# Two image blocks: depthwise convolution, selective scan and FP8 feed-forward

A Trainium2 kernel in raw Bass, and a series of changes to it. Each change is traced through the code, then its result is given.

The kernel loops over images with `Fori` on all five engines, and each image passes through two layers of layer norm, input projection, 3x3 convolution, a selective scan in both directions, gating, output projection and an FP8 feed-forward. The scan runs in three chunks of 768 positions for each direction and 48 steps per chunk. The tensor engine writes product groups into two alternating PSUM slots of 1536 columns, and each group is released by the engine that drains it through a `taken` count. The sync engine loads weights and images, moves the split `hi`, `mid` and `lo` parts, and stores results. Two plain semaphores, `once` and `prepared`, order the setup, and semaphores wrapped in `Tick` order the image loop; each `Tick` has a fixed number of counts per image, and waits ask for `img * per + k`.

## The inputs

The reference program's inputs, by name, type and shape:

~~~text
x: float32 [16, 48, 48, 96]
L0_conv_in_proj_w: float32 [384, 96]
L0_conv_conv_w: float32 [3, 3, 1, 192]
L0_conv_conv_b: float32 [192]
L0_conv_x_proj_w: float32 [4, 38, 192]
L0_conv_dt_proj_w: float32 [4, 192, 6]
L0_conv_dt_proj_b: float32 [4, 192]
L0_conv_A_log: float32 [4, 192, 16]
L0_conv_Ds: float32 [4, 192]
L0_conv_out_proj_w: float32 [96, 192]
L0_conv_e1_w: float32 [384, 192]
L0_conv_e1_b: float32 [384]
L0_conv_bn1_g: float32 [384]
L0_conv_bn1_b: float32 [384]
L0_conv_bn1_m: float32 [384]
L0_conv_bn1_v: float32 [384]
L0_conv_e2_w: float32 [3, 3, 1, 384]
L0_conv_e2_b: float32 [384]
L0_conv_bn2_g: float32 [384]
L0_conv_bn2_b: float32 [384]
L0_conv_bn2_m: float32 [384]
L0_conv_bn2_v: float32 [384]
L0_conv_e3_w: float32 [96, 384]
L0_conv_e3_b: float32 [96]
L0_conv_se1_w: float32 [48, 96]
L0_conv_se1_b: float32 [48]
L0_conv_se2_w: float32 [96, 48]
L0_conv_se2_b: float32 [96]
L0_ffn_W1: float32 [384, 96]
L0_ffn_b1: float32 [384]
L0_ffn_W2: float32 [96, 384]
L0_ffn_b2: float32 [96]
L1_conv_in_proj_w: float32 [384, 96]
L1_conv_conv_w: float32 [192, 1, 3, 3]
L1_conv_conv_b: float32 [192]
L1_conv_x_proj_weight: float32 [4, 38, 192]
L1_conv_dt_projs_weight: float32 [4, 192, 6]
L1_conv_dt_projs_bias: float32 [4, 192]
L1_conv_A_logs: float32 [768, 16]
L1_conv_Ds: float32 [768]
L1_conv_out_norm_w: float32 [192]
L1_conv_out_norm_b: float32 [192]
L1_conv_out_proj_w: float32 [96, 192]
L1_ffn_W1: float32 [384, 96]
L1_ffn_b1: float32 [384]
L1_ffn_W2: float32 [96, 384]
L1_ffn_b2: float32 [96]
~~~

## The kernel

This version passes the check below. Parts that the changes do not touch are left out, as marked.

~~~python
from contextlib import ExitStack
import concourse.bass as bass
from concourse import mybir
import numpy as np
ALU = mybir.AluOpType
ACT = mybir.ActivationFunctionType
F32, BF16, F16, F8 = mybir.dt.float32, mybir.dt.bfloat16, mybir.dt.float16, mybir.dt.float8e5
ds = bass.ds
H = W = 48
L = H * W
C = 96
D = 192
N = 16
R = 6
HID = 4 * C
P0, P1 = 128, D - 128
PW = W + 2
PAD = PW * PW
HALF = L // 2
PIECES = ((0, 512), (512, 512), (1024, HALF - 1024))
CH = 16 * W
CHUNKS = L // CH
HC = CH // 2
STEPS = 3 * N
RING = 8
CRING = 3
YLAG = 2
BLK = L // 128
MODEL = "L0", "L1"
W_COLS = {}
# ... lines 31 to 52 left out
NW = _columns()
NF = 2 * (HID + 3 * C)
class Tick:
    def __init__(self, handle, per):
        self.sem, self.per, self.made = handle, per, 0
    def inc(self, ins, times=1, by=1):
        self.made += times * by
        ins.then_inc(self.sem, by)
    def at(self, img, k):
        assert 0 < k <= self.per, (self.sem, k)
        return img * self.per + k
GROUPS = []
def _groups():
    def both(name, eng):
        for h in (0, 1):
            GROUPS.append((f"{name} {h}", eng))
# ... lines 69 to 91 left out
G_AT = {name: i for i, (name, _) in enumerate(GROUPS)}
assert len(G_AT) == len(GROUPS)
def _rank(name):
    i = G_AT[name]
    eng = GROUPS[i][1]
    return eng, sum(e == eng for _, e in GROUPS[:i + 1])
def program(nc, x_in, w_in, f_in, s_in, x_out):
    NB = x_in.shape[0]
    ctx = ExitStack()
    with ctx:
        def sb(name, shape, dt=F32):
            return ctx.enter_context(nc.sbuf_tensor(name, shape, dt))
        def tick(name, per):
            t = Tick(ctx.enter_context(nc.semaphore(name)), per)
            ticks.append(t)
            return t
        ticks = []
        Wt = sb("Wt", [128, NW])
        S = sb("S", [96, STEPS * 128], BF16)
        wq1 = sb("wq1", [C, 2 * HID], F8)
        wq2 = sb("wq2", [128, 2 * 3 * C], F8)
        bq8 = sb("bq8", [128, 8], F8)
        bq = sb("bq", [128, 8])
        A = sb("A", [128, 4 * STEPS])
        bns = sb("bns", [128, 6])
        bnb = sb("bnb", [128, 6])
        dsum = sb("dsum", [128, 4])
        small = sb("small", [128, 8])
        xs = sb("xs", [C, L])
        z0, z1 = sb("z0", [128, L]), sb("z1", [P1, L])
        u0, uz = sb("u0", [128, L]), sb("uz", [128, L])
        ys = sb("ys", [128, 3, L])
        xio = sb("xio", [128, BLK, C])
        carry = sb("carry", [128, STEPS])
        arena = sb("arena", [128, 21000])
        def area(at, n, p=128):
            return arena[0:p, at:at + n]
        delta = area(0, 3 * CH).rearrange("p (t c) -> p t c", t=3)
        du = area(3 * CH, 3 * CH).rearrange("p (t c) -> p t c", t=3)
        decay = area(6 * CH, 2 * CH).rearrange("p (b c) -> p b c", b=2)
        csb = area(8 * CH, CRING * CH).rearrange("p (b c) -> p b c", b=CRING)
# ... lines 133 to 162 left out
        ps = ctx.enter_context(nc.psum_tensor("ps", [128, 8 * 512], F32))
# ... lines 164 to 166 left out
        BANKS = ((0, 512), (512, CH - 512))
        def w(name, p=128, lo_=0, a=0, n=None):
            c0, size = W_COLS[name]
            return Wt[lo_:lo_ + p, c0 + a:c0 + a + (size if n is None else n)]
        def gps(name, p=128, n=HALF):
            base = (G_AT[name] % 2) * 1536
            return ps[0:p, base:base + n]
        def img_view(ap):
            return ap.rearrange("p (h w) -> p h w", w=W)
        def col_view(ap):
            return ap.rearrange("p (h w) -> p w h", w=W)
        def inner(padded, half):
            v = padded.rearrange("p (h w) -> p h w", w=PW)
            return v[:, 1 + 24 * half:25 + 24 * half, 1:1 + W]
        def tap(padded, k):
            v = padded.rearrange("p (h w) -> p h w", w=PW)
            return v[:, k // 3:k // 3 + H, k % 3:k % 3 + W]
        NG = len(GROUPS)
        once = ctx.enter_context(nc.semaphore("weights_in"))
        prepared = ctx.enter_context(nc.semaphore("weights_prepared"))
        x_loaded = tick("x_loaded", 16)
        out_stored = tick("out_stored", 16)
        grp_ready = tick("group_ready", NG)
        taken = {e: tick(f"group_taken_{e}", sum(g[1] == e for g in GROUPS)) for e in ("act", "dve")}
        ln_square = tick("ln_square", 8)
        ln_rec = tick("ln_reciprocal", 8)
        ln_norm = tick("ln_normed", 8)
        pads_zero = tick("pads_zeroed", 3)
        conv_tap = tick("conv_tap", 2 * 18 + 27)
        u_ready = tick("u_ready", 6)
        t2_ready = tick("t2_ready", 3)
        hidden = tick("hidden_ready", 12)
        xp_ready = tick("xproj_ready", 12)
        hi_ready = tick("hi_ready", 12)
        dts_ready = tick("dts_ready", 12)
        res_ready = tick("residue_ready", 12)
# ... lines 203 to 222 left out
        yzb_in = tick("y_bottom_moved", 32)
        merged = tick("y_merge_step", 4 + 2 + 4 + 6)
        ysq_ready = tick("y_squared", 4)
        y_rec = tick("y_reciprocal", 2)
        hid_bias = tick("hidden_biased", 12)
        o_bias = tick("ffn_out_biased", 4)
        se_sum = tick("se_sum", 1)
        x_ready = tick("x_updated", 5)
        block = ctx.enter_context(nc.Block())
        def took(eng, img, name):
            e, k = _rank(name)
            eng.wait_ge(taken[e].sem, taken[e].at(img, k))
        def take(ins, name):
            taken[_rank(name)[0]].inc(ins)
        def group(eng, img, name):
            eng.wait_ge(grp_ready.sem, grp_ready.at(img, G_AT[name] + 1))
        saves = STEPS // RING
        @block.sync
        def _(sp):
            sp.dma_start(Wt[:, :], w_in).then_inc(once, 16)
            sp.dma_start(S[:, :], s_in).then_inc(once, 16)
            sp.dma_start(fw, f_in).then_inc(once, 16)
            with sp.Fori(0, NB) as img:
                x_loaded.inc(sp.dma_start(xio[:, :, :], x_in[ds(img, 1), :, :].rearrange(
                    "o (t p) c -> p (o t) c", p=128)), by=16)
                for l in (0, 1):
                    for q in (0, 1):
                        with sp.Fori(0, CHUNKS) as ch:
                            k = (2 * l + q) * CHUNKS + 1
                            sp.wait_ge(hi_ready.sem, hi_ready.at(img, k) + ch)
                            sp.wait_ge(mid_ready.sem, mid_ready.at(img, k) + ch)
                            sp.wait_ge(lo_ready.sem, lo_ready.at(img, k) + ch)
                            for i, part in enumerate((hi, mid, lo)):
                                for j, dst in enumerate((partB, partC)):
                                    parts_in.inc(sp.dma_start(dst[32 * i:32 * i + 32, :],
                                                              part[32 * j:32 * j + 32, :]), times=CHUNKS, by=16)
                    sp.wait_ge(y_out.sem, y_out.at(img, 18 * (l + 1)))
                    yzb_in.inc(sp.dma_start(yzb, ys[64:128, 2, :]), by=16)
                took(sp, img, "store 1")
                out_stored.inc(sp.dma_start(x_out[ds(img, 1), :, :].rearrange("o (t p) c -> p (o t) c", p=128),
                                            xio[:, :, :]), by=16)
                sp.wait_ge(out_stored.sem, out_stored.at(img, 16))
        @block.tensor
        def _(pe):
            pe.wait_ge(once, 48)
            pe.wait_ge(prepared, 14)
            def products(name, img, jobs, p, free_of=2):
                g = G_AT[name]
                if g >= 2:
                    took(pe, img, GROUPS[g - 2][0])
                out = gps(name, p)
                for a, n in PIECES:
                    for j, (lhsT, rhs) in enumerate(jobs):
                        last = pe.matmul(out[:, a:a + n], lhsT, rhs[:, a:a + n], start=(j == 0),
                                         stop=(j == len(jobs) - 1))
                grp_ready.inc(last)
            def halves(ap, h):
                return ap[:, h * HALF:(h + 1) * HALF]
            def layernorm(img, i):
                for h in (0, 1):
                    products(f"mean {i} {h}", img, [(w("mean96", C), halves(xs[:, :], h))], C)
                for h in (0, 1):
                    pe.wait_ge(ln_square.sem, ln_square.at(img, 2 * i + h + 1))
                    products(f"var {i} {h}", img, [(w("mean96", C), halves(sq, h))], C)
            with pe.Fori(0, NB) as img:
                pe.wait_ge(x_loaded.sem, x_loaded.at(img, 16))
                for h in (0, 1):
                    for t in range(BLK // 2):
                        last = pe.transpose(gps(f"load {h}", C)[:, 128 * t:128 * t + 128],
                                            xio[:, BLK // 2 * h + t, :], w("ident"))
                    grp_ready.inc(last)
                for l in (0, 1):
                    if l == 0:
                        took(pe, img, "load 1")
                    else:
                        pe.wait_ge(x_ready.sem, x_ready.at(img, 3))
                    layernorm(img, 2 * l)
                    for m in range(4):
                        for h in (0, 1):
                            if m == 0:
                                pe.wait_ge(ln_norm.sem, ln_norm.at(img, 4 * l + h + 1))
                            mp = 64 if m == 3 else 128
                            products(f"in {l} {m} {h}", img,
                                     [(w(MODEL[l] + "in", C, 0, 128 * m, mp), halves(xn, h))], mp)
                    pe.wait_ge(u_ready.sem, u_ready.at(img, 3 * l + 3))
                    took(pe, img, f"in {l} 3 1")
                    for q in (0, 1):
                        lq = MODEL[l] + str(q)
                        first = (2 * l + q) * CHUNKS
                        with pe.Fori(0, CHUNKS) as ch:
                            off = pe.snap(ch * CH if q == 0 else ch * -CH + (CHUNKS - 1) * CH)
                            cols = pe.snap(ch * (CH // H) if q == 0 else ch * -(CH // H) + (CHUNKS - 1) * (CH // H))
                            for j in (0, 1):
                                o = ps[0:76, 512 * j:512 * j + HC]
                                pe.matmul(o, w(lq + "xa"), u0[:, ds(off + j * HC, HC)], start=True, stop=False)
                                pe.matmul(o, w(lq + "xb"), col_view(u0[:, :])[:, ds(cols + j * (HC // H), HC // H), :],
                                          start=False, stop=False)
                                last = pe.matmul(o, w(lq + "xz"), uz[:, ds(off + j * HC, HC)], start=False,
                                                 stop=True)
                            xp_ready.inc(last, times=CHUNKS)
                            pe.wait_ge(dts_ready.sem, dts_ready.at(img, first + 1) + ch)
                            for t in range(3):
                                for j in (0, 1):
# ... lines 326 to 328 left out
                            dtp_ready.inc(last, times=CHUNKS)
                            pe.wait_ge(parts_in.sem, parts_in.at(img, 96 * (first + 1)) + ch * 96)
                            pe.wait_ge(relu_ready.sem, relu_ready.at(img, first + 1) + ch)
                            pe.wait_ge(lo_ready.sem, lo_ready.at(img, first + 1) + ch)
                            base = pe.snap(img * (12 * STEPS) + first * STEPS + ch * STEPS)
                            for s in range(STEPS + YLAG):
# ... lines 335 to 349 left out
                                if r >= 0:
                                    t, n_ = divmod(r, N)
                                    if n_ == 0 and t:
                                        pe.wait_ge(y_out.sem, img * y_out.per + (3 * first + t) + ch * 3)
                                    if n_ == 0 and q:
                                        for a, n in BANKS:
# ... lines 356 to 362 left out
                                    y_added.inc(last, times=CHUNKS)
                            pe.wait_ge(y_out.sem, img * y_out.per + (3 * first + 3) + ch * 3)
                    pe.wait_ge(y_out.sem, y_out.at(img, 18 * (l + 1)))
                    if l == 1:
                        pe.wait_ge(merged.sem, merged.at(img, 10))
                        for h in (0, 1):
                            products(f"mean y {h}", img, [(w("mean192"), halves(ys[:, 0, :], h)),
                                                          (w("mean192", P1), halves(ys[0:P1, 2, :], h))], 128)
                        for h in (0, 1):
                            pe.wait_ge(ysq_ready.sem, ysq_ready.at(img, 2 * h + 2))
                            products(f"var y {h}", img, [(w("mean192"), halves(ysq, h)),
                                                         (w("mean192", P1), halves(ysq1, h))], 128)
                    pe.wait_ge(merged.sem, merged.at(img, 6 if l == 0 else 16))
                    for h in (0, 1):
                        products(f"out {l} {h}", img, [(w(MODEL[l] + "out0"), halves(ys[:, 0, :], h)),
                                                       (w(MODEL[l] + "out1", P1), halves(ys[0:P1, 2, :], h))], C)
                    if l == 0:
# ... lines 380 to 389 left out
                        took(pe, img, "e3 0")
                        grp_ready.inc(pe.matmul(gps("se1", C // 2, 1), w("se1", C), small[0:C, 2:3], start=True,
                                                stop=True))
                        took(pe, img, "se1")
                        grp_ready.inc(pe.matmul(gps("se2", C, 1), w("se2", C // 2), small[0:C // 2, 3:4], start=True,
                                                stop=True))
                    if l == 0:
                        pe.wait_ge(x_ready.sem, x_ready.at(img, 1))
                    else:
                        took(pe, img, "out 1 1")
                    layernorm(img, 2 * l + 1)
                    for m in range(3):
                        for h in (0, 1):
                            if m == 0:
                                pe.wait_ge(ln_norm.sem, ln_norm.at(img, 4 * l + 2 + h + 1))
                            products(f"w1 {l} {m} {h}", img,
                                     [(wq1[:, HID * l + 128 * m:HID * l + 128 * m + 128], halves(xn8, h))], 128)
                    for h in (0, 1):
                        pe.wait_ge(hidden.sem, hidden.at(img, 6 * l + 5 + h))
                        products(f"w2 {l} {h}", img,
                                 [(wq2[:, (3 * l + m) * C:(3 * l + m + 1) * C], halves(h8[:, m, :], h))
                                  for m in range(3)], C)
                pe.wait_ge(x_ready.sem, x_ready.at(img, 5))
                for h in (0, 1):
                    g = G_AT[f"store {h}"]
                    took(pe, img, GROUPS[g - 2][0])
                    for t in range(BLK // 2):
                        last = pe.transpose(gps(f"store {h}")[:, 128 * t:128 * t + C],
                                            xs[:, h * HALF + 128 * t:h * HALF + 128 * t + 128],
                                            w("ident", C, 0, 0, C))
                    grp_ready.inc(last)
                for h in (0, 1):
                    took(pe, img, f"store {h}")
        @block.scalar
        def _(act):
            act.wait_ge(once, 48)
            act.wait_ge(prepared, 2)
            act.activation(A[:, :], w("alog"), ACT.Exp).then_inc(prepared, 1)
            act.activation(bns[:, :], w("bnv"), ACT.Sqrt, bias=small[:, 1:2]).then_inc(prepared, 1)
            act.wait_ge(prepared, 14)
            def halves(ap, h):
                return ap[:, h * HALF:(h + 1) * HALF]
            def layernorm(img, i):
                for h in (0, 1):
                    took(act, img, f"mean {i} {h}")
                    ln_square.inc(act.activation(halves(sq, h), halves(xm, h), ACT.Square))
                for h in (0, 1):
                    group(act, img, f"var {i} {h}")
                    take(act.activation(halves(rs[0:C, :], h), gps(f"var {i} {h}", C), ACT.Sqrt,
                                        bias=small[0:C, i % 2:i % 2 + 1]), f"var {i} {h}")
            with act.Fori(0, NB) as img:
# ... lines 441 to 443 left out
                for l in (0, 1):
# ... lines 445 to 463 left out
                    for q in (0, 1):
                        lq = MODEL[l] + str(q)
                        first = (2 * l + q) * CHUNKS
                        with act.Fori(0, CHUNKS) as ch:
                            off = act.snap(ch * CH if q == 0 else ch * -CH + (CHUNKS - 1) * CH)
                            def at(tick_):
                                return tick_.at(img, first + 1) + ch
# ... lines 471 to 481 left out
                            for t in range(3):
                                abs_ready.inc(act.activation(
                                    soft[:, t, :].rearrange("p (j c) -> p j c", j=2),
                                    ps[:, 1024 + 1024 * t:2048 + 1024 * t].rearrange("p (j c) -> p j c", j=2)[:, :, 0:HC],
                                    ACT.Abs, bias=w(lq + "dtb", 128, 0, t, 1)), times=CHUNKS)
                            act.wait_ge(abs_ready.sem, abs_ready.at(img, 3 * first + 3) + ch * 3)
                            exp_ready.inc(act.activation(soft, soft, ACT.Exp, scale=-1.0), times=CHUNKS)
                            act.wait_ge(exp_ready.sem, at(exp_ready))
# ... lines 490 to 492 left out
                            def take_y(t):
                                act.wait_ge(y_added.sem, base + N * (t + 1))
                                y_out.inc(act.activation(ys[:, t, ds(off, CH)], yps, ACT.Copy),
                                          times=CHUNKS)
# ... lines 497 to 546 left out
                    for h in (0, 1):
                        group(act, img, f"w2 {l} {h}")
                        take(act.activation(halves(o16, h), gps(f"w2 {l} {h}", C), ACT.Copy), f"w2 {l} {h}")
                for h in (0, 1):
                    group(act, img, f"store {h}")
                    take(act.activation(xio[:, BLK // 2 * h:BLK // 2 * (h + 1), :],
                                        gps(f"store {h}").rearrange("p (t c) -> p t c", c=128)[:, :, 0:C], ACT.Copy),
                         f"store {h}")
        @block.vector
        def _(ve):
            ve.memset(small[:, 0:1], 1e-6).then_inc(prepared, 1)
            ve.memset(small[:, 1:2], 1e-5).then_inc(prepared, 1)
            ve.wait_ge(once, 48)
            ve.wait_ge(prepared, 4)
            ve.tensor_scalar(A[:, :], A[:, :], -1.0, None, ALU.mult).then_inc(prepared, 1)
            ve.reciprocal(bns[:, :], bns[:, :]).then_inc(prepared, 1)
            ve.wait_ge(prepared, 6)
            ve.tensor_tensor(bns[:, :], bns[:, :], w("bng"), ALU.mult).then_inc(prepared, 1)
            ve.tensor_tensor(bnb[:, :], w("bncb"), w("bnm"), ALU.subtract).then_inc(prepared, 1)
            ve.wait_ge(prepared, 8)
            ve.tensor_tensor(bnb[:, :], bnb[:, :], bns[:, :], ALU.mult).then_inc(prepared, 1)
            ve.wait_ge(prepared, 9)
            ve.tensor_tensor(bnb[:, :], bnb[:, :], w("bnb"), ALU.add).then_inc(prepared, 1)
            for l in (0, 1):
                for k, name in enumerate(("ds0", "ds1")):
                    last = ve.reduce_sum(dsum[:, 2 * l + k:2 * l + k + 1], w(MODEL[l] + name),
                                         axis=mybir.AxisListType.X)
            last.then_inc(prepared, 1)
            ve.tensor_copy(wq1[:, :], fw[0:C, 0:2 * HID], saturate=False)
            ve.tensor_copy(wq2[:, :], fw[:, 2 * HID:NF], saturate=False).then_inc(prepared, 1)
            for l in (0, 1):
                ve.tensor_copy(bq8[:, 4 * l:4 * l + 3], w(MODEL[l] + "b1"), saturate=False)
                last = ve.tensor_copy(bq8[:, 4 * l + 3:4 * l + 4], w(MODEL[l] + "b2"), saturate=False)
            last.then_inc(prepared, 1)
            ve.wait_ge(prepared, 13)
            ve.tensor_copy(bq[:, :], bq8[:, :]).then_inc(prepared, 1)
            ve.wait_ge(prepared, 14)
            def halves(ap, h):
                return ap[:, h * HALF:(h + 1) * HALF]
            def layernorm(img, i, out):
                for h in (0, 1):
                    name = f"mean {i} {h}"
                    group(ve, img, name)
                    take(ve.tensor_tensor(halves(xm, h), halves(xs[:, :], h), gps(name, C), ALU.subtract), name)
                for h in (0, 1):
                    took(ve, img, f"var {i} {h}")
                    ln_rec.inc(ve.reciprocal(halves(rs[0:C, :], h), halves(rs[0:C, :], h)))
                for h in (0, 1):
                    ve.wait_ge(ln_rec.sem, ln_rec.at(img, 2 * i + h + 1))
                    kw = {"saturate": False} if i % 2 else {}
                    ln_norm.inc(ve.tensor_tensor(halves(out, h), halves(xm, h), halves(rs[0:C, :], h), ALU.mult, **kw))
            def conv(img, done, tiles):
                n = len(tiles)
                for k in range(9):
                    for i, (src, wt, bias, dst) in enumerate(tiles):
                        if k:
                            ve.wait_ge(conv_tap.sem, conv_tap.at(img, done + n * (k - 1) + i + 1))
                            ins = ve.scalar_tensor_tensor(out=img_view(dst), in0=tap(src, k), scalar=wt[:, k:k + 1],
                                                          in1=img_view(dst), op0=ALU.mult, op1=ALU.add)
                        elif bias is None:
                            ins = ve.tensor_scalar(img_view(dst), tap(src, k), wt[:, k:k + 1], None, ALU.mult)
                        else:
                            ins = ve.tensor_scalar(img_view(dst), tap(src, k), wt[:, k:k + 1], bias, ALU.mult, ALU.add)
                        conv_tap.inc(ins)
            with ve.Fori(0, NB) as img:
                for l in (0, 1):
                    if l == 0:
                        took(ve, img, "load 1")
                    layernorm(img, 2 * l, xn)
                    took(ve, img, f"in {l} 1 1")
                    conv(img, 45 * l, [(pad[0], w(MODEL[l] + "cw0"), w(MODEL[l] + "cb0"), acc[0]),
                                       (pad[1], w(MODEL[l] + "cwz"), w(MODEL[l] + "cbz"), acc[1])])
                    for q in (0, 1):
                        lq = MODEL[l] + str(q)
                        first = (2 * l + q) * CHUNKS
                        carried = (2 * l + q) * (1 + CHUNKS * saves) + 1
                        carry_ready.inc(ve.memset(carry[:, :], 0.0))
                        with ve.Fori(0, CHUNKS) as ch:
                            off = ve.snap(ch * CH if q == 0 else ch * -CH + (CHUNKS - 1) * CH)
                            cols = ve.snap(ch * (CH // H) if q == 0 else ch * -(CH // H) + (CHUNKS - 1) * (CH // H))
                            def at(tick_):
                                return tick_.at(img, first + 1) + ch
                            ve.wait_ge(carry_ready.sem, carry_ready.at(img, carried) + ch * saves)
                            ve.wait_ge(hi_ready.sem, at(hi_ready))
                            xp = ps[:, 0:1024].rearrange("p (j c) -> p j c", j=2)[:, :, 0:HC]
                            res_ready.inc(ve.tensor_tensor(res[0:64, :].rearrange("p (j c) -> p j c", j=2), xp[0:64],
                                                           hi[0:64, :].rearrange("p (j c) -> p j c", j=2),
                                                           ALU.subtract), times=CHUNKS)
                            ve.wait_ge(mid_ready.sem, at(mid_ready))
                            lo_ready.inc(ve.tensor_tensor(lo[0:64, :], res[0:64, :], mid[0:64, :], ALU.subtract),
                                         times=CHUNKS)
                            ve.wait_ge(dtp_ready.sem, at(dtp_ready))
                            for t in range(3):
                                ve.wait_ge(abs_ready.sem, abs_ready.at(img, 3 * first + t + 1) + ch * 3)
                                last = ve.tensor_scalar(delta[:, t, :].rearrange("p (j c) -> p j c", j=2), ps[
                                    :, 1024 + 1024 * t:2048 + 1024 * t].rearrange("p (j c) -> p j c", j=2)[:, :, 0:HC],
# ... lines 643 to 656 left out
                            def order(ap):
                                return ap if q == 0 else ap[:, ::-1]
                            end = CH - 1 if q == 0 else 0
                            for s in range(STEPS):
# ... lines 661 to 668 left out
                                if s >= RING and s % RING == 0:
                                    ve.wait_ge(carry_ready.sem, carry_ready.at(img, carried) + s // RING + ch * saves)
                                h_ready.inc(ve.tensor_tensor_scan(order(hbuf[:, s % RING, :]), order(decay[:, s % 2, :]),
                                                                  order(drive[s % 2]), carry[:, s:s + 1], ALU.mult,
# ... lines 673 to 681 left out
                    if l == 0 or True:
# ... lines 683 to 685 left out
                        merged.inc(ve.tensor_tensor(img_view(y1), img_view(y1), col_view(yzb), ALU.add))
                        ve.wait_ge(merged.sem, merged.at(img, m0 + 1))
                        merged.inc(ve.scalar_tensor_tensor(out=y0, in0=u0[:, :], scalar=dsum[:, 2 * l:2 * l + 1],
                                                           in1=y0, op0=ALU.mult, op1=ALU.add))
                        ve.wait_ge(merged.sem, merged.at(img, m0 + 2))
                        merged.inc(ve.scalar_tensor_tensor(out=y1, in0=uz[0:P1, :],
                                                           scalar=dsum[0:P1, 2 * l + 1:2 * l + 2],
                                                           in1=y1, op0=ALU.mult, op1=ALU.add))
                        m0 += 4
                    if l == 1:
                        ve.wait_ge(merged.sem, merged.at(img, m0))
                        for h in (0, 1):
                            name = f"mean y {h}"
# ... lines 699 to 707 left out
                        for k, y in enumerate((y0, y1)):
                            ve.wait_ge(merged.sem, merged.at(img, m0 + k + 1))
                            p = (128, P1)[k]
                            merged.inc(ve.tensor_scalar(y, y, w(f"onw{k}", p), w(f"onb{k}", p), ALU.mult, ALU.add))
                        m0 += 4
                    for k, (y, z) in enumerate(((y0, z0), (y1, z1))):
                        ve.wait_ge(merged.sem, merged.at(img, m0 - 1 + k))
                        merged.inc(ve.tensor_tensor(y, y, z[:, :], ALU.mult))
                    for h in (0, 1):
# ... lines 717 to 719 left out
                    if l == 0:
                        took(ve, img, "e1 2 1")
                        conv(img, 18, [(tpad[m], w("e2w", 128, 0, 9 * m, 9), None, t2[m]) for m in range(3)])
                        took(ve, img, "e3 1")
                        se_sum.inc(ve.tensor_tensor(small[0:C, 2:3], small[0:C, 5:6], small[0:C, 6:7], ALU.add))
                        took(ve, img, "se2")
                        took(ve, img, "out 0 1")
                        x_ready.inc(ve.scalar_tensor_tensor(out=xs[:, :], in0=tt, scalar=small[0:C, 4:5],
                                                            in1=xs[:, :], op0=ALU.mult, op1=ALU.add))
                    layernorm(img, 2 * l + 1, xn8)
                    for m in range(3):
                        for h in (0, 1):
                            took(ve, img, f"w1 {l} {m} {h}")
                            hid_bias.inc(ve.tensor_scalar(halves(h16b[:, m, :], h), halves(h16[:, m, :], h),
                                                          bq[:, 4 * l + m:4 * l + m + 1], None, ALU.add))
                            ve.wait_ge(hid_bias.sem, hid_bias.at(img, 6 * l + 2 * m + h + 1))
                            hidden.inc(ve.tensor_scalar(halves(h8[:, m, :], h), halves(h16b[:, m, :], h), 0.0, None,
                                                        ALU.max, saturate=False))
                    for h in (0, 1):
                        took(ve, img, f"w2 {l} {h}")
                        o_bias.inc(ve.tensor_scalar(halves(o16b, h), halves(o16, h), bq[0:C, 4 * l + 3:4 * l + 4],
                                                    None, ALU.add))
                        ve.wait_ge(o_bias.sem, o_bias.at(img, 2 * l + h + 1))
                        x_ready.inc(ve.tensor_tensor(halves(xs[:, :], h), halves(xs[:, :], h), halves(o16b, h),
                                                     ALU.add))
                    ve.wait_ge(x_ready.sem, x_ready.at(img, 3 + 2 * l))
        @block.gpsimd
        def _(pool):
            with pool.Fori(0, NB) as img:
                for l in (0, 1):
                    if l == 0:
                        group(pool, img, "load 1")
                    else:
                        pool.wait_ge(x_ready.sem, x_ready.at(img, 3))
                    pads_zero.inc(pool.memset(area(4 * L, 2 * PAD), 0.0))
                    for q in (0, 1):
                        first = (2 * l + q) * CHUNKS
                        with pool.Fori(0, CHUNKS) as ch:
                            base = pool.snap(img * (12 * STEPS) + first * STEPS + ch * STEPS)
                            for s in range(STEPS):
                                pool.wait_ge(csb_ready.sem, base + (s + 1))
                                if s >= CRING:
                                    pool.wait_ge(y_added.sem, base + (s - CRING + 1))
                                pool.wait_ge(h_ready.sem, base + (s + 1))
                                g_ready.inc(pool.tensor_tensor(gbuf[:, s % CRING, :], hbuf[:, s % RING, :],
                                                               csb[:, s % CRING, :], ALU.mult), times=CHUNKS)
                    if l == 0:
                        pool.wait_ge(merged.sem, merged.at(img, 6))
                        pads_zero.inc(pool.memset(area(0, 3 * PAD), 0.0))
    for t in ticks:
        assert t.made == t.per, (t.sem, t.made, t.per)
def _pack(inp):
    out = np.zeros((128, NW), np.float32)
    def put(name, a, row=0):
        a = np.asarray(a, np.float32)
        if a.ndim == 1:
            a = a[:, None]
        c0, size = W_COLS[name]
        assert a.shape[1] <= size, (name, a.shape)
        out[row:row + a.shape[0], c0:c0 + a.shape[1]] = a
    def tiles(a, n=3):
        a = a.reshape(n, 128, -1)
        return a.transpose(1, 0, 2).reshape(128, -1)
# ... lines 783 to 869 left out
def kernel(**inputs):
# ... lines 871 to 876 left out
    aps = {k: nc.dram_tensor(f"in_{k}", a.shape, mybir.dt.from_np(a.dtype), kind="ExternalInput").ap()
           for k, a in arrays.items()}
    out = nc.dram_tensor("out_0", arrays["x"].shape, F32, kind="ExternalOutput").ap()
# ... lines 880 to 883 left out
~~~

## The check

Each version is built for the chip and then run in the instruction-level simulator with its race detector on. The run must end, and the outputs must be finite and agree with the reference within bounds. A version can fail by a data race (a PSUM bank conflict among them), a semaphore race, a deadlock, NaN or inf, wrong values, a read of memory that it has not written, or a refusal by the build. The simulator fills memory that was never written with NaN and refuses most reads of bytes that still belong to an earlier tile.

## Change 1, to the kernel above

~~~diff
--- before.py
+++ after.py
@@ -304,14 +304,14 @@
                             mp = 64 if m == 3 else 128
                             products(f"in {l} {m} {h}", img,
                                      [(w(MODEL[l] + "in", C, 0, 128 * m, mp), halves(xn, h))], mp)
-                    pe.wait_ge(u_ready.sem, u_ready.at(img, 3 * l + 3))
-                    took(pe, img, f"in {l} 3 1")
                     for q in (0, 1):
                         lq = MODEL[l] + str(q)
                         first = (2 * l + q) * CHUNKS
                         with pe.Fori(0, CHUNKS) as ch:
                             off = pe.snap(ch * CH if q == 0 else ch * -CH + (CHUNKS - 1) * CH)
                             cols = pe.snap(ch * (CH // H) if q == 0 else ch * -(CH // H) + (CHUNKS - 1) * (CH // H))
+                            pe.wait_ge(u_ready.sem, u_ready.at(img, 3 * l + 3))
+                            took(pe, img, f"in {l} 3 1")
                             for j in (0, 1):
                                 o = ps[0:76, 512 * j:512 * j + HC]
                                 pe.matmul(o, w(lq + "xa"), u0[:, ds(off + j * HC, HC)], start=True, stop=False)
~~~

The tensor engine's waits on `u_ready` and on the release of `in {l} 3 1` move from before the `q` loop to the start of each chunk iteration. Two things are to be checked: whether every matmul reading `u0` or `uz` still follows the `u_ready` count for its layer, and whether the chunk's first write to `ps[0:76, ...]` still follows the release of the `in` groups' banks.

`tick("u_ready", 6)` gives six counts per image, so `u_ready.at(img, 3 * l + 3)` asks for `img * 6 + 3` in layer 0 and `img * 6 + 6` in layer 1. Between the old place and the new one stand only Python names, the `Fori` header and the snaps of `off` and `cols`. With `CHUNKS` = 2304 / 768 = 3 and two values of `q`, the wait runs six times per layer, each time ahead of the matmuls on `u0`, `col_view(u0[:, :])` and `uz`. The count only rises, so the five repeats pass. Every read follows the count.

`gps` alternates two slots, at columns 0 and 1536. Each call of `products` has waited for the release of its `GROUPS[g - 2]`, so after `in {l} 3 1` only `in {l} 3 0` and `in {l} 3 1` can still be open. `both` lists two halves under one engine and `_rank` counts per engine, so the release of half 1 includes half 0. `took` stands before the chunk's first write, to columns 0:384 and 512:896, so the `in` groups' banks are free.

Verdict: it passes the check.

Result: the version passed the check.

## Change 2, to the kernel above

This one passes the check and is taken as given; some later changes start from it.

~~~diff
--- before.py
+++ after.py
@@ -234,6 +234,14 @@
             eng.wait_ge(taken[e].sem, taken[e].at(img, k))
         def take(ins, name):
             taken[_rank(name)[0]].inc(ins)
+        def wait_apart(eng, *waits):
+            waits = [(sem, eng.snap(value)) for sem, value in waits]
+            eng.wait_ge(prepared, 14)
+            for sem, value in waits:
+                eng.wait_ge(sem, value)
+        def taken_at(img, name):
+            e, k = _rank(name)
+            return taken[e].sem, taken[e].at(img, k)
         def group(eng, img, name):
             eng.wait_ge(grp_ready.sem, grp_ready.at(img, G_AT[name] + 1))
         saves = STEPS // RING
@@ -732,7 +740,7 @@
                             took(ve, img, f"w1 {l} {m} {h}")
                             hid_bias.inc(ve.tensor_scalar(halves(h16b[:, m, :], h), halves(h16[:, m, :], h),
                                                           bq[:, 4 * l + m:4 * l + m + 1], None, ALU.add))
-                            ve.wait_ge(hid_bias.sem, hid_bias.at(img, 6 * l + 2 * m + h + 1))
+                            wait_apart(ve, (hid_bias.sem, hid_bias.at(img, 6 * l + 2 * m + h + 1)))
                             hidden.inc(ve.tensor_scalar(halves(h8[:, m, :], h), halves(h16b[:, m, :], h), 0.0, None,
                                                         ALU.max, saturate=False))
                     for h in (0, 1):
~~~

## Change 3, on top of change 2

~~~diff
--- before.py
+++ after.py
@@ -249,16 +249,15 @@
         def _(sp):
             sp.dma_start(Wt[:, :], w_in).then_inc(once, 16)
             sp.dma_start(S[:, :], s_in).then_inc(once, 16)
-            sp.dma_start(fw, f_in).then_inc(once, 16)
+            sp.dma_start(fw, f_in).then_inc(out_stored.sem, 16)
             with sp.Fori(0, NB) as img:
+                sp.wait_ge(out_stored.sem, img * 16 + 16)
                 x_loaded.inc(sp.dma_start(xio[:, :, :], x_in[ds(img, 1), :, :].rearrange(
                     "o (t p) c -> p (o t) c", p=128)), by=16)
                 for l in (0, 1):
                     for q in (0, 1):
                         with sp.Fori(0, CHUNKS) as ch:
                             k = (2 * l + q) * CHUNKS + 1
-                            sp.wait_ge(hi_ready.sem, hi_ready.at(img, k) + ch)
-                            sp.wait_ge(mid_ready.sem, mid_ready.at(img, k) + ch)
                             sp.wait_ge(lo_ready.sem, lo_ready.at(img, k) + ch)
                             for i, part in enumerate((hi, mid, lo)):
                                 for j, dst in enumerate((partB, partC)):
@@ -269,14 +268,16 @@
                 took(sp, img, "store 1")
                 out_stored.inc(sp.dma_start(x_out[ds(img, 1), :, :].rearrange("o (t p) c -> p (o t) c", p=128),
                                             xio[:, :, :]), by=16)
-                sp.wait_ge(out_stored.sem, out_stored.at(img, 16))
+            sp.wait_ge(out_stored.sem, NB * 16 + 16)
         @block.tensor
         def _(pe):
-            pe.wait_ge(once, 48)
+            pe.wait_ge(once, 32)
             pe.wait_ge(prepared, 14)
-            def products(name, img, jobs, p, free_of=2):
+            def products(name, img, jobs, p, apart=None):
                 g = G_AT[name]
-                if g >= 2:
+                if apart is not None:
+                    wait_apart(pe, taken_at(img, GROUPS[g - 2][0]), *apart)
+                elif g >= 2:
                     took(pe, img, GROUPS[g - 2][0])
                 out = gps(name, p)
                 for a, n in PIECES:
@@ -312,8 +313,6 @@
                             mp = 64 if m == 3 else 128
                             products(f"in {l} {m} {h}", img,
                                      [(w(MODEL[l] + "in", C, 0, 128 * m, mp), halves(xn, h))], mp)
-                    pe.wait_ge(u_ready.sem, u_ready.at(img, 3 * l + 3))
-                    took(pe, img, f"in {l} 3 1")
                     for q in (0, 1):
                         lq = MODEL[l] + str(q)
                         first = (2 * l + q) * CHUNKS
@@ -430,7 +429,7 @@
                     took(pe, img, f"store {h}")
         @block.scalar
         def _(act):
-            act.wait_ge(once, 48)
+            act.wait_ge(once, 32)
             act.wait_ge(prepared, 2)
             act.activation(A[:, :], w("alog"), ACT.Exp).then_inc(prepared, 1)
             act.activation(bns[:, :], w("bnv"), ACT.Sqrt, bias=small[:, 1:2]).then_inc(prepared, 1)
@@ -564,7 +563,8 @@
         def _(ve):
             ve.memset(small[:, 0:1], 1e-6).then_inc(prepared, 1)
             ve.memset(small[:, 1:2], 1e-5).then_inc(prepared, 1)
-            ve.wait_ge(once, 48)
+            ve.wait_ge(once, 32)
+            ve.wait_ge(out_stored.sem, 16)
             ve.wait_ge(prepared, 4)
             ve.tensor_scalar(A[:, :], A[:, :], -1.0, None, ALU.mult).then_inc(prepared, 1)
             ve.reciprocal(bns[:, :], bns[:, :]).then_inc(prepared, 1)
@@ -600,7 +600,7 @@
                     took(ve, img, f"var {i} {h}")
                     ln_rec.inc(ve.reciprocal(halves(rs[0:C, :], h), halves(rs[0:C, :], h)))
                 for h in (0, 1):
-                    ve.wait_ge(ln_rec.sem, ln_rec.at(img, 2 * i + h + 1))
+                    wait_apart(ve, (ln_rec.sem, ln_rec.at(img, 2 * i + h + 1)))
                     kw = {"saturate": False} if i % 2 else {}
                     ln_norm.inc(ve.tensor_tensor(halves(out, h), halves(xm, h), halves(rs[0:C, :], h), ALU.mult, **kw))
             def conv(img, done, tiles):
@@ -756,9 +756,9 @@
             with pool.Fori(0, NB) as img:
                 for l in (0, 1):
                     if l == 0:
-                        group(pool, img, "load 1")
+                        wait_apart(pool, (grp_ready.sem, grp_ready.at(img, G_AT["load 1"] + 1)))
                     else:
-                        pool.wait_ge(x_ready.sem, x_ready.at(img, 3))
+                        wait_apart(pool, (x_ready.sem, x_ready.at(img, 3)))
                     pads_zero.inc(pool.memset(area(4 * L, 2 * PAD), 0.0))
                     for q in (0, 1):
                         first = (2 * l + q) * CHUNKS
@@ -772,7 +772,7 @@
                                 g_ready.inc(pool.tensor_tensor(gbuf[:, s % CRING, :], hbuf[:, s % RING, :],
                                                                csb[:, s % CRING, :], ALU.mult), times=CHUNKS)
                     if l == 0:
-                        pool.wait_ge(merged.sem, merged.at(img, 6))
+                        wait_apart(pool, (merged.sem, merged.at(img, 6)))
                         pads_zero.inc(pool.memset(area(0, 3 * PAD), 0.0))
     for t in ticks:
         assert t.made == t.per, (t.sem, t.made, t.per)
~~~

The change counts the `fw` load on `out_stored`, drops several waits on the sync and tensor engines, and uses `wait_apart` on vector and gpsimd. Two things are to be checked: whether `lo_ready` alone orders the sync engine's reads of `hi` and `mid`, and whether the scan's first matmuls remain ordered after the writes of `u0` and `uz` and the release of `in {l} 3 1`.

On the vector engine `res` is computed after `ve.wait_ge(hi_ready.sem, at(hi_ready))`, and `lo` after `ve.wait_ge(mid_ready.sem, at(mid_ready))`. The instruction that writes `lo` raises `lo_ready`. The sync engine's `k` equals `first + 1`, so its `lo_ready` wait names the same chunk. That count therefore stands behind the writes of `hi` and `mid`, and this place holds.

After `products` for `in {l} 3 1`, the tensor engine enters the chunk loop, takes two snaps and issues the matmul on `u0[:, ds(off + j * HC, HC)]`. In image 0, layer 0, its earlier waits concern `once`, `prepared`, `x_loaded`, `ln_square`, `ln_norm` and group releases. The writes of `u0` and `uz` are counted on `u_ready`, and the diff removes the tensor engine's only wait on it ahead of this matmul.

In image 0, layer 0, chunk 0, that matmul reads columns 0:384 of `u0` while they have never been written. The release of `in {l} 3 1` is lost too, so the same matmul may overwrite undrained PSUM. The `u0` fault is likely met first.

Verdict: it reads memory that it has not written, or goes out of bounds.

Result: the version read memory that it had not written, or went out of bounds.

~~~text
RuntimeError: Attempt to read data for sbuf tensor u0 (id: 20) accessed memory that's uninitialized
~~~

## Change 4, on top of change 2

~~~diff
--- before.py
+++ after.py
@@ -249,16 +249,15 @@
         def _(sp):
             sp.dma_start(Wt[:, :], w_in).then_inc(once, 16)
             sp.dma_start(S[:, :], s_in).then_inc(once, 16)
-            sp.dma_start(fw, f_in).then_inc(once, 16)
+            sp.dma_start(fw, f_in).then_inc(out_stored.sem, 16)
             with sp.Fori(0, NB) as img:
+                sp.wait_ge(out_stored.sem, img * 16 + 16)
                 x_loaded.inc(sp.dma_start(xio[:, :, :], x_in[ds(img, 1), :, :].rearrange(
                     "o (t p) c -> p (o t) c", p=128)), by=16)
                 for l in (0, 1):
                     for q in (0, 1):
                         with sp.Fori(0, CHUNKS) as ch:
                             k = (2 * l + q) * CHUNKS + 1
-                            sp.wait_ge(hi_ready.sem, hi_ready.at(img, k) + ch)
-                            sp.wait_ge(mid_ready.sem, mid_ready.at(img, k) + ch)
                             sp.wait_ge(lo_ready.sem, lo_ready.at(img, k) + ch)
                             for i, part in enumerate((hi, mid, lo)):
                                 for j, dst in enumerate((partB, partC)):
@@ -269,14 +268,16 @@
                 took(sp, img, "store 1")
                 out_stored.inc(sp.dma_start(x_out[ds(img, 1), :, :].rearrange("o (t p) c -> p (o t) c", p=128),
                                             xio[:, :, :]), by=16)
-                sp.wait_ge(out_stored.sem, out_stored.at(img, 16))
+            sp.wait_ge(out_stored.sem, NB * 16 + 16)
         @block.tensor
         def _(pe):
-            pe.wait_ge(once, 48)
+            pe.wait_ge(once, 32)
             pe.wait_ge(prepared, 14)
-            def products(name, img, jobs, p, free_of=2):
+            def products(name, img, jobs, p, apart=None):
                 g = G_AT[name]
-                if g >= 2:
+                if apart is not None:
+                    wait_apart(pe, taken_at(img, GROUPS[g - 2][0]), *apart)
+                elif g >= 2:
                     took(pe, img, GROUPS[g - 2][0])
                 out = gps(name, p)
                 for a, n in PIECES:
@@ -320,6 +321,8 @@
                         with pe.Fori(0, CHUNKS) as ch:
                             off = pe.snap(ch * CH if q == 0 else ch * -CH + (CHUNKS - 1) * CH)
                             cols = pe.snap(ch * (CH // H) if q == 0 else ch * -(CH // H) + (CHUNKS - 1) * (CH // H))
+                            pe.wait_ge(u_ready.sem, u_ready.at(img, 3 * l + 3))
+                            took(pe, img, f"in {l} 3 1")
                             for j in (0, 1):
                                 o = ps[0:76, 512 * j:512 * j + HC]
                                 pe.matmul(o, w(lq + "xa"), u0[:, ds(off + j * HC, HC)], start=True, stop=False)
@@ -408,15 +411,13 @@
                     layernorm(img, 2 * l + 1)
                     for m in range(3):
                         for h in (0, 1):
-                            if m == 0:
-                                pe.wait_ge(ln_norm.sem, ln_norm.at(img, 4 * l + 2 + h + 1))
                             products(f"w1 {l} {m} {h}", img,
-                                     [(wq1[:, HID * l + 128 * m:HID * l + 128 * m + 128], halves(xn8, h))], 128)
+                                     [(wq1[:, HID * l + 128 * m:HID * l + 128 * m + 128], halves(xn8, h))], 128,
+                                     [(ln_norm.sem, ln_norm.at(img, 4 * l + 2 + h + 1))] if m == 0 else [])
                     for h in (0, 1):
-                        pe.wait_ge(hidden.sem, hidden.at(img, 6 * l + 5 + h))
                         products(f"w2 {l} {h}", img,
                                  [(wq2[:, (3 * l + m) * C:(3 * l + m + 1) * C], halves(h8[:, m, :], h))
-                                  for m in range(3)], C)
+                                  for m in range(3)], C, [(hidden.sem, hidden.at(img, 6 * l + 5 + h))])
                 pe.wait_ge(x_ready.sem, x_ready.at(img, 5))
                 for h in (0, 1):
                     g = G_AT[f"store {h}"]
@@ -430,7 +431,7 @@
                     took(pe, img, f"store {h}")
         @block.scalar
         def _(act):
-            act.wait_ge(once, 48)
+            act.wait_ge(once, 32)
             act.wait_ge(prepared, 2)
             act.activation(A[:, :], w("alog"), ACT.Exp).then_inc(prepared, 1)
             act.activation(bns[:, :], w("bnv"), ACT.Sqrt, bias=small[:, 1:2]).then_inc(prepared, 1)
@@ -564,7 +565,8 @@
         def _(ve):
             ve.memset(small[:, 0:1], 1e-6).then_inc(prepared, 1)
             ve.memset(small[:, 1:2], 1e-5).then_inc(prepared, 1)
-            ve.wait_ge(once, 48)
+            ve.wait_ge(once, 32)
+            ve.wait_ge(out_stored.sem, 16)
             ve.wait_ge(prepared, 4)
             ve.tensor_scalar(A[:, :], A[:, :], -1.0, None, ALU.mult).then_inc(prepared, 1)
             ve.reciprocal(bns[:, :], bns[:, :]).then_inc(prepared, 1)
@@ -600,7 +602,7 @@
                     took(ve, img, f"var {i} {h}")
                     ln_rec.inc(ve.reciprocal(halves(rs[0:C, :], h), halves(rs[0:C, :], h)))
                 for h in (0, 1):
-                    ve.wait_ge(ln_rec.sem, ln_rec.at(img, 2 * i + h + 1))
+                    wait_apart(ve, (ln_rec.sem, ln_rec.at(img, 2 * i + h + 1)))
                     kw = {"saturate": False} if i % 2 else {}
                     ln_norm.inc(ve.tensor_tensor(halves(out, h), halves(xm, h), halves(rs[0:C, :], h), ALU.mult, **kw))
             def conv(img, done, tiles):
@@ -756,9 +758,9 @@
             with pool.Fori(0, NB) as img:
                 for l in (0, 1):
                     if l == 0:
-                        group(pool, img, "load 1")
+                        wait_apart(pool, (grp_ready.sem, grp_ready.at(img, G_AT["load 1"] + 1)))
                     else:
-                        pool.wait_ge(x_ready.sem, x_ready.at(img, 3))
+                        wait_apart(pool, (x_ready.sem, x_ready.at(img, 3)))
                     pads_zero.inc(pool.memset(area(4 * L, 2 * PAD), 0.0))
                     for q in (0, 1):
                         first = (2 * l + q) * CHUNKS
@@ -772,7 +774,7 @@
                                 g_ready.inc(pool.tensor_tensor(gbuf[:, s % CRING, :], hbuf[:, s % RING, :],
                                                                csb[:, s % CRING, :], ALU.mult), times=CHUNKS)
                     if l == 0:
-                        pool.wait_ge(merged.sem, merged.at(img, 6))
+                        wait_apart(pool, (merged.sem, merged.at(img, 6)))
                         pads_zero.inc(pool.memset(area(0, 3 * PAD), 0.0))
     for t in ticks:
         assert t.made == t.per, (t.sem, t.made, t.per)
~~~

The change counts the `fw` load on `out_stored`, repeats the `u_ready` and `in {l} 3 1` waits per chunk, drops two sync-engine waits, and widens `wait_apart`'s use. Two things are to be checked: whether the shifted `out_stored` counts order `fw`'s readers and each reuse of `xio`, and whether `lo_ready` alone orders the sync engine's reads of `hi` and `mid`.

The `fw` load brings `out_stored` to 16, and each image's store adds 16. `sp.wait_ge(out_stored.sem, img * 16 + 16)` stands before the load of `xio`, so it needs `fw` plus all `img` earlier stores; the last wait, `NB * 16 + 16`, needs every store. The page "DMA: Bandwidth & Descriptors" of the Trainium skill says that only the full 16 means the data has landed and that transfers in flight on one semaphore can fill each other's counts. Here the sync engine waits for the full count before anything else adds, so one transfer that counts on `out_stored` is in flight at a time. `ve.wait_ge(out_stored.sem, 16)` thus means `fw`, ahead of the copies into `wq1` and `wq2`. `once` now has two loads, and 32 is both.

The vector engine writes `res` after its `hi_ready` wait and `lo` after its `mid_ready` wait, and the `lo` instruction raises `lo_ready`. The sync engine's `k` is `first + 1`, the same chunk, so `lo_ready` stands behind `hi` and `mid`. All three parts are complete before the moves into `partB` and `partC`. Each new `wait_apart` call still waits for the counts that it replaces, in `products` for the release of `GROUPS[g - 2]` as well, and `prepared` reaches 14 without the tensor engine or Pool, so the added wait on it cannot deadlock.

Verdict: it passes the check.

Result: the version passed the check.

## Change 5, on top of change 4

~~~diff
--- before.py
+++ after.py
@@ -123,6 +123,7 @@
         ys = sb("ys", [128, 3, L])
         xio = sb("xio", [128, BLK, C])
         carry = sb("carry", [128, STEPS])
+        idle = sb("idle", [128, 4])
         arena = sb("arena", [128, 21000])
         def area(at, n, p=128):
             return arena[0:p, at:at + n]
@@ -184,6 +185,7 @@
         NG = len(GROUPS)
         once = ctx.enter_context(nc.semaphore("weights_in"))
         prepared = ctx.enter_context(nc.semaphore("weights_prepared"))
+        idle_zero = ctx.enter_context(nc.semaphore("idle_zeroed"))
         x_loaded = tick("x_loaded", 16)
         out_stored = tick("out_stored", 16)
         grp_ready = tick("group_ready", NG)
@@ -234,14 +236,6 @@
             eng.wait_ge(taken[e].sem, taken[e].at(img, k))
         def take(ins, name):
             taken[_rank(name)[0]].inc(ins)
-        def wait_apart(eng, *waits):
-            waits = [(sem, eng.snap(value)) for sem, value in waits]
-            eng.wait_ge(prepared, 14)
-            for sem, value in waits:
-                eng.wait_ge(sem, value)
-        def taken_at(img, name):
-            e, k = _rank(name)
-            return taken[e].sem, taken[e].at(img, k)
         def group(eng, img, name):
             eng.wait_ge(grp_ready.sem, grp_ready.at(img, G_AT[name] + 1))
         saves = STEPS // RING
@@ -275,11 +269,13 @@
             pe.wait_ge(prepared, 14)
             def products(name, img, jobs, p, apart=None):
                 g = G_AT[name]
-                if apart is not None:
-                    wait_apart(pe, taken_at(img, GROUPS[g - 2][0]), *apart)
-                elif g >= 2:
+                if g >= 2:
                     took(pe, img, GROUPS[g - 2][0])
                 out = gps(name, p)
+                if apart is not None:
+                    for sem, value in apart:
+                        pe.wait_ge(sem, value)
+                    pe.matmul(gps(name)[:, 0:2], S[:, 0:128], S[:, 0:2], start=True, stop=True)
                 for a, n in PIECES:
                     for j, (lhsT, rhs) in enumerate(jobs):
                         last = pe.matmul(out[:, a:a + n], lhsT, rhs[:, a:a + n], start=(j == 0),
@@ -313,8 +309,6 @@
                             mp = 64 if m == 3 else 128
                             products(f"in {l} {m} {h}", img,
                                      [(w(MODEL[l] + "in", C, 0, 128 * m, mp), halves(xn, h))], mp)
-                    pe.wait_ge(u_ready.sem, u_ready.at(img, 3 * l + 3))
-                    took(pe, img, f"in {l} 3 1")
                     for q in (0, 1):
                         lq = MODEL[l] + str(q)
                         first = (2 * l + q) * CHUNKS
@@ -602,7 +596,9 @@
                     took(ve, img, f"var {i} {h}")
                     ln_rec.inc(ve.reciprocal(halves(rs[0:C, :], h), halves(rs[0:C, :], h)))
                 for h in (0, 1):
-                    wait_apart(ve, (ln_rec.sem, ln_rec.at(img, 2 * i + h + 1)))
+                    ve.wait_ge(ln_rec.sem, ln_rec.at(img, 2 * i + h + 1))
+                    if i % 2:
+                        ve.memset(idle[:, 2:3], 0.0)
                     kw = {"saturate": False} if i % 2 else {}
                     ln_norm.inc(ve.tensor_tensor(halves(out, h), halves(xm, h), halves(rs[0:C, :], h), ALU.mult, **kw))
             def conv(img, done, tiles):
@@ -742,7 +738,8 @@
                             took(ve, img, f"w1 {l} {m} {h}")
                             hid_bias.inc(ve.tensor_scalar(halves(h16b[:, m, :], h), halves(h16[:, m, :], h),
                                                           bq[:, 4 * l + m:4 * l + m + 1], None, ALU.add))
-                            wait_apart(ve, (hid_bias.sem, hid_bias.at(img, 6 * l + 2 * m + h + 1)))
+                            ve.wait_ge(hid_bias.sem, hid_bias.at(img, 6 * l + 2 * m + h + 1))
+                            ve.memset(idle[:, 2:3], 0.0)
                             hidden.inc(ve.tensor_scalar(halves(h8[:, m, :], h), halves(h16b[:, m, :], h), 0.0, None,
                                                         ALU.max, saturate=False))
                     for h in (0, 1):
@@ -755,12 +752,16 @@
                     ve.wait_ge(x_ready.sem, x_ready.at(img, 3 + 2 * l))
         @block.gpsimd
         def _(pool):
+            pool.memset(idle[:, 0:2], 0.0).then_inc(idle_zero, 1)
+            pool.wait_ge(idle_zero, 1)
+            pool.tensor_tensor(idle[:, 1:2], idle[:, 0:1], idle[:, 0:1], ALU.add)
             with pool.Fori(0, NB) as img:
                 for l in (0, 1):
                     if l == 0:
-                        wait_apart(pool, (grp_ready.sem, grp_ready.at(img, G_AT["load 1"] + 1)))
+                        pool.wait_ge(grp_ready.sem, grp_ready.at(img, G_AT["load 1"] + 1))
                     else:
-                        wait_apart(pool, (x_ready.sem, x_ready.at(img, 3)))
+                        pool.wait_ge(x_ready.sem, x_ready.at(img, 3))
+                    pool.tensor_tensor(idle[:, 1:2], idle[:, 0:1], idle[:, 0:1], ALU.add)
                     pads_zero.inc(pool.memset(area(4 * L, 2 * PAD), 0.0))
                     for q in (0, 1):
                         first = (2 * l + q) * CHUNKS
@@ -774,7 +775,8 @@
                                 g_ready.inc(pool.tensor_tensor(gbuf[:, s % CRING, :], hbuf[:, s % RING, :],
                                                                csb[:, s % CRING, :], ALU.mult), times=CHUNKS)
                     if l == 0:
-                        wait_apart(pool, (merged.sem, merged.at(img, 6)))
+                        pool.wait_ge(merged.sem, merged.at(img, 6))
+                        pool.tensor_tensor(idle[:, 1:2], idle[:, 0:1], idle[:, 0:1], ALU.add)
                         pads_zero.inc(pool.memset(area(0, 3 * PAD), 0.0))
     for t in ticks:
         assert t.made == t.per, (t.sem, t.made, t.per)
~~~

The change replaces `wait_apart` with plain waits, most followed by a small extra instruction on `idle` or PSUM, and leaves `u_ready` waited on only per chunk. Two things are to be checked: whether the extra matmul into `gps(name)[:, 0:2]` touches only released columns and leaves the group's result intact, and whether repeated writes to `idle` are ordered against every other access to those columns.

`took` on `GROUPS[g - 2]`, which has the same parity and so the same slot, precedes the extra matmul into `gps(name)[:, 0:2]`. The job's first matmul follows on the same engine, where matmuls complete in program order, and its `start=True` overwrites those two columns. For `w2` only partitions 0 to 95 are read back. This place holds.

Before its loop the Pool engine waits on `idle_zero`, which covers the memset, and then writes `idle[:, 1:2]` with a `tensor_tensor` that raises no semaphore. In image 0, layer 0, it waits on `grp_ready` for `load 1`, a tensor-engine count that says nothing of that add, and writes `idle[:, 1:2]` again. Two writes of one column stand with no semaphore between them: a data race.

By the page "GPSIMD Engine Reference" of the Trainium skill, each core serves its own 16 partitions and finishes its share before the next; both adds write 0.0, so a chip would not be harmed. The vector engine's two `idle[:, 2:3]` memsets in `layernorm` have the same fault, but run first at `i` = 1, after the scan.

Verdict: it fails with a data race.

Result: the version failed with a data race.

~~~text
RaceCondition: Single-core race (core 0)
WRITE(idle) without proper synchronization with prior op WRITE(idle) which is Pool instruction #7, but this WRITE is only synchronized with Pool instructions through #5.
Prior Instruction I-7984 :  PL TensorTensor wait:S[idle_zeroed]>=1 out=[dt.float32@idle_set+1:[[4, 128], [1, 1]]] in=[dt.float32@idle_set:[[4, 128], [1, 1]], dt.float32@idle_set:[[4, 128], [1, 1]]] op=AluOpType.add 
Current Instruction I-7995 :  PL TensorTensor wait:S[group_ready]>=R[Pool_tmp_7992] out=[dt.float32@idle_set+1:[[4, 128], [1, 1]]] in=[dt.float32@idle_set:[[4, 128], [1, 1]], dt.float32@idle_set:[[4, 128], [1, 1]]] op=AluOpType.add 
~~~

## Change 6, on top of change 4

~~~diff
--- before.py
+++ after.py
@@ -182,6 +182,7 @@
             v = padded.rearrange("p (h w) -> p h w", w=PW)
             return v[:, k // 3:k // 3 + H, k % 3:k % 3 + W]
         NG = len(GROUPS)
+        carrier = {}
         once = ctx.enter_context(nc.semaphore("weights_in"))
         prepared = ctx.enter_context(nc.semaphore("weights_prepared"))
         x_loaded = tick("x_loaded", 16)
@@ -235,10 +236,9 @@
         def take(ins, name):
             taken[_rank(name)[0]].inc(ins)
         def wait_apart(eng, *waits):
-            waits = [(sem, eng.snap(value)) for sem, value in waits]
-            eng.wait_ge(prepared, 14)
             for sem, value in waits:
                 eng.wait_ge(sem, value)
+            eng.reg_add(carrier[eng], carrier[eng], 1)
         def taken_at(img, name):
             e, k = _rank(name)
             return taken[e].sem, taken[e].at(img, k)
@@ -293,6 +293,8 @@
                 for h in (0, 1):
                     pe.wait_ge(ln_square.sem, ln_square.at(img, 2 * i + h + 1))
                     products(f"var {i} {h}", img, [(w("mean96", C), halves(sq, h))], C)
+            carrier[pe] = pe.alloc_register("pe_carrier")
+            pe.reg_mov(carrier[pe], 0)
             with pe.Fori(0, NB) as img:
                 pe.wait_ge(x_loaded.sem, x_loaded.at(img, 16))
                 for h in (0, 1):
@@ -313,8 +315,6 @@
                             mp = 64 if m == 3 else 128
                             products(f"in {l} {m} {h}", img,
                                      [(w(MODEL[l] + "in", C, 0, 128 * m, mp), halves(xn, h))], mp)
-                    pe.wait_ge(u_ready.sem, u_ready.at(img, 3 * l + 3))
-                    took(pe, img, f"in {l} 3 1")
                     for q in (0, 1):
                         lq = MODEL[l] + str(q)
                         first = (2 * l + q) * CHUNKS
@@ -591,6 +591,7 @@
             ve.wait_ge(prepared, 13)
             ve.tensor_copy(bq[:, :], bq8[:, :]).then_inc(prepared, 1)
             ve.wait_ge(prepared, 14)
+            ve.memset(carry[:, :], 0.0)
             def halves(ap, h):
                 return ap[:, h * HALF:(h + 1) * HALF]
             def layernorm(img, i, out):
@@ -618,6 +619,8 @@
                         else:
                             ins = ve.tensor_scalar(img_view(dst), tap(src, k), wt[:, k:k + 1], bias, ALU.mult, ALU.add)
                         conv_tap.inc(ins)
+            carrier[ve] = ve.alloc_register("dve_carrier")
+            ve.reg_mov(carrier[ve], 0)
             with ve.Fori(0, NB) as img:
                 for l in (0, 1):
                     if l == 0:
@@ -755,6 +758,8 @@
                     ve.wait_ge(x_ready.sem, x_ready.at(img, 3 + 2 * l))
         @block.gpsimd
         def _(pool):
+            carrier[pool] = pool.alloc_register("pool_carrier")
+            pool.reg_mov(carrier[pool], 0)
             with pool.Fori(0, NB) as img:
                 for l in (0, 1):
                     if l == 0:
~~~

In `wait_apart` a `reg_add` on a per-engine `carrier` register replaces the snaps and the `prepared` wait; the tensor engine's waits before the `q` loop go, and an early `carry` memset is added. Two things are to be checked: whether each engine's `carrier` is allocated and set before `wait_apart` uses it, and whether the early `carry` memset is ordered before every later access to `carry`.

`carrier[pe]`, `carrier[ve]` and `carrier[pool]` are each filled by `alloc_register` and set by `reg_mov(..., 0)` directly before that engine's `Fori`. Every call of `wait_apart` lies inside those loops, and neither the scalar nor the sync engine calls it. The `reg_add` touches no semaphore. Pool loses its `prepared` wait, but its first wait is on `load 1`, raised by the tensor engine after `pe.wait_ge(prepared, 14)`.

The early `ve.memset(carry[:, :], 0.0)` raises nothing. Before the counted memset of `carry`, the vector engine waits on `ln_rec` and on `conv_tap` up to its sixteenth count, all raised by vector instructions issued after the early memset. The page "PSUM — Partial Sum Buffer" of the Trainium skill says that VectorE's queue is strict FIFO, so those counts stand behind it. The scan reads `carry[:, s:s + 1]` only after the `carry_ready` wait that includes the counted memset.

The `u_ready` and `in {l} 3 1` waits remain inside the chunk loop, ahead of its first matmul.

Verdict: it passes the check.

Result: the version passed the check.

## Change 7, on top of change 4

~~~diff
--- before.py
+++ after.py
@@ -313,8 +313,6 @@
                             mp = 64 if m == 3 else 128
                             products(f"in {l} {m} {h}", img,
                                      [(w(MODEL[l] + "in", C, 0, 128 * m, mp), halves(xn, h))], mp)
-                    pe.wait_ge(u_ready.sem, u_ready.at(img, 3 * l + 3))
-                    took(pe, img, f"in {l} 3 1")
                     for q in (0, 1):
                         lq = MODEL[l] + str(q)
                         first = (2 * l + q) * CHUNKS
~~~

The tensor engine's waits on `u_ready` and the release of `in {l} 3 1` before the `q` loop are deleted, leaving the copies inside the chunk loop. Two things are to be checked: whether the remaining `u_ready` wait precedes every matmul that reads `u0` or `uz`, and whether the remaining release wait precedes every PSUM write that reuses the banks of the `in` groups.

The chunk loop still holds `pe.wait_ge(u_ready.sem, u_ready.at(img, 3 * l + 3))`, directly after the snaps of `off` and `cols`. Between the deleted lines and this copy the tensor engine issues no matmul: `lq` and `first` are Python values, and the rest is the `Fori` header and the snaps. At `q` = 0, `ch` = 0 the wait asks for `img * 6 + 3` or `img * 6 + 6` before the first matmul on `u0`. The other five trips of a layer ask for the same value, which a rising count has already met. Every read of `u0` and `uz` comes after it.

The copy of `took(pe, img, f"in {l} 3 1")` follows in the same iteration. When the `in` products end, `products` has already waited for every group up to two back, so only `in {l} 3 0` and `in {l} 3 1` can be unreleased. `both` gives two halves one engine, and `_rank` counts that engine's releases, so half 1's count includes half 0. The next PSUM writes, columns 0:384 and 512:896 of `ps[0:76]` and then the columns from 1024 up, are issued after this wait.

Verdict: it passes the check.

Result: the version passed the check.
